# A change to a kernel

A Trainium2 kernel in Tile for eight cores. Each change is traced through the code before it is run; then its result is given, and at the end why.

## The inputs

From the reference program:

~~~python
kernel_name = 'mk_decoder_preln_d1_seqx_r4_030a76'
~~~

The reference program's inputs, by name, type and shape, before any split over the cores:

~~~text
x: bfloat16 [8, 256, 256]
ctx_1024: bfloat16 [8, 77, 256]
L0_attn_Wq: bfloat16 [256, 256]
L0_attn_Wk: bfloat16 [256, 256]
L0_attn_Wv: bfloat16 [256, 256]
L0_attn_Wo: bfloat16 [256, 256]
L0_xattn_Wq: bfloat16 [256, 256]
L0_xattn_bq: bfloat16 [256]
L0_xattn_Wk: bfloat16 [256, 256]
L0_xattn_bk: bfloat16 [256]
L0_xattn_Wv: bfloat16 [256, 256]
L0_xattn_bv: bfloat16 [256]
L0_xattn_Wo: bfloat16 [256, 256]
L0_xattn_bo: bfloat16 [256]
L0_ffn_w1: bfloat16 [1024, 256]
L0_ffn_conv_w: bfloat16 [1024, 1, 3]
L0_ffn_conv_b: bfloat16 [1024]
L0_ffn_w2: bfloat16 [256, 1024]
~~~

## The kernel

This version passes the check below.

~~~python
import concourse.bass as bass
import concourse.tile as tile
from concourse import mybir
from concourse.kernels.custom_comms.mesh import tile_mesh_allgather_device
from concourse.replica_groups import PhysicalAddress, get_dma_mask_from_physical, logical_to_physical_core_id
ALU = mybir.AluOpType
ACT = mybir.ActivationFunctionType
AX = mybir.AxisListType
BF = mybir.dt.bfloat16
FH = mybir.dt.float16
F32 = mybir.dt.float32
P = 128
H = 16
NORM_LO, NORM_HI = 5.0, 3.0e4
DEN_LO, DEN_HI = 1e-30, 1e20
def input_shard_spec():
    b = (("core_a", "core_b", "hbm"), None, None)
    return {"x": b, "ctx_1024": b, "L0_ffn_w1": b[:2], "L0_ffn_w2": (None, b[0]), "L0_ffn_conv_w": b}
def kernel(tc, ins, outs):
    nc = tc.nc
    out = outs[0]
    V, S, G, T = nc.vector, nc.scalar, nc.gpsimd, nc.tensor
    GROUPS = [list(range(8))]
    with (
        tc.sbuf_pool(name="sb", bufs=1) as sb,
        tc.sbuf_pool(name="wk", bufs=2) as wk,
        tc.psum_pool(name="px", bufs=2) as px,
        tc.psum_pool(name="pu", bufs=2) as pu,
        tc.psum_pool(name="pm", bufs=2) as pm,
        tc.manual_schedule(engines={mybir.EngineType.PE, mybir.EngineType.Activation, mybir.EngineType.DVE}),
    ):
        def pmt(shape, dt=F32):
            return pm.tile(shape, dt, name="m")
        cache = {}
        def once(shape, dt, name):
            if name not in cache:
                cache[name] = sb.tile(shape, dt, name=name)
            return cache[name]
        xs = sb.tile([P, 2, 256], BF, name="xs")
        nc.sync.dma_start(out=xs[:, 0], in_=ins["x"][0, 0:P])
        nc.scalar.dma_start(out=xs[:, 1], in_=ins["x"][0, P:2 * P])
        wn = sb.tile([P, 3, 2, 256], BF, name="wn")
        for i, nm in enumerate(["L0_attn_Wq", "L0_attn_Wk", "L0_attn_Wv"]):
            nc.sync.dma_start(out=wn[:, i], in_=ins[nm].rearrange("(t p) d -> p t d", p=P))
        w1s = sb.tile([P, 256], BF, name="w1s")
        nc.sync.dma_start(out=w1s[:], in_=ins["L0_ffn_w1"][:, :])
        w2s = sb.tile([P, 2, P], BF, name="w2s")
        nc.sync.dma_start(out=w2s[:], in_=ins["L0_ffn_w2"].rearrange("(t p) j -> p t j", p=P))
        ctx = sb.tile([P, 256], BF, name="ctx")
        nc.sync.dma_start(out=ctx[0:77, :], in_=ins["ctx_1024"][0])
        won = sb.tile([P, 2, 256], BF, name="won")
        nc.sync.dma_start(out=won[:], in_=ins["L0_attn_Wo"].rearrange("(t p) d -> p t d", p=P))
        xw = {}
        for nm in ["Wk", "Wv", "Wq"]:
            xw[nm] = sb.tile([P, 2, 256], BF, name="x" + nm)
            nc.sync.dma_start(out=xw[nm][:], in_=ins["L0_xattn_" + nm].rearrange("(t p) d -> p t d", p=P))
        xb = sb.tile([1, 4, 256], BF, name="xb")
        for i, nm in enumerate(["bq", "bk", "bv", "bo"]):
            nc.sync.dma_start(out=xb[:, i], in_=ins["L0_xattn_" + nm].rearrange("(a d) -> a d", a=1))
        wop = sb.tile([P, 8, 256], BF, name="wop")
        for j in range(4):
            nc.sync.dma_start(out=wop[32 * j:32 * j + 32], in_=ins["L0_xattn_Wo"].rearrange("(l r) d -> r l d", r=32))
        cb = sb.tile([P, 512], BF, name="cb")
        for j in range(4):
            nc.sync.dma_start(out=cb[32 * j:32 * j + 1, :], in_=ins["L0_ffn_conv_b"][512 * (j % 2):512 * (j % 2) + 512].rearrange("(a d) -> a d", a=1))
        eps = sb.tile([P, 1], F32, name="eps")
        V.memset(eps[:], 1e-5)
        idb = sb.tile([P, P], BF, name="idb")
        V.memset(idb[:], 0.0)
        G.affine_select(out=idb[:], in_=idb[:], compare_op=ALU.not_equal, fill=1.0, base=0,
                        pattern=[[-1, P]], channel_multiplier=1)
        cw = sb.tile([P, 3], BF, name="cw")
        nc.gpsimd.dma_start(out=cw[:], in_=ins["L0_ffn_conv_w"].rearrange("p a k -> p (a k)"))
        junk = sb.tile([P, 1], F32, name="junk")
        S.activation(out=junk[:], in_=eps[:], func=ACT.Sqrt)
        dz = sb.tile([P, 512], BF, name="dz")
        V.memset(dz[:], 0.0)
        def warm(n, pool=None):
            d = pmt([P, 512]) if pool is None else pool.tile([P, 512], F32, name="u" if pool is pu else "x")
            for i in range(n):
                T.matmul(d[:], lhsT=dz[:, 0:P], rhs=dz[:], start=True, stop=True,
                         skip_group_check=True)
        warm(7)
        F = sb.tile([P, 2, 2, H, 32], FH, name="F")
        V.memset(F[:], 0.0)
        G.memset(F[:, :, 0, :, 17:19], 1.0)
        G.memset(F[:, :, 1, :, 18:19], 1.0)
        onesr = sb.tile([P, 256], BF, name="onesr")
        V.memset(onesr[:], 1.0)
        negone = sb.tile([P, 1], F32, name="negone")
        V.memset(negone[:], -1.0)
        sqs = [sb.tile([P, 2 * H, 17], F32, name=f"sq{t}") for t in range(2)]
        for t in range(2):
            G.memset(sqs[t][:, :, 16:17], -1.0)
        nhalf = sb.tile([P, 1], F32, name="nhalf")
        V.memset(nhalf[:], -0.5)
        off = sb.tile([P, 1], F32, name="off")
        V.memset(off[:], -1536.0)
        poff = sb.tile([P, 1], F32, name="poff")
        V.memset(poff[:], 1536.0)
        pm1 = sb.tile([P, 2], F32, name="pm1")
        V.memset(pm1[:, 0:1], 1.0)
        V.memset(pm1[:, 1:2], -1.0)
        idh = sb.tile([P, P], FH, name="idh")
        G.tensor_copy(out=idh[:], in_=idb[:])
        onesf = sb.tile([P, P], F32, name="onesf")
        G.memset(onesf[:], 1.0)
        vn = sb.tile([P, 2, H, 17], BF, name="vn")
        G.memset(vn[:, :, :, 16:17], 1.0)
        wkp = sb.tile([P, 2, H, 32], BF, name="wkp")
        G.memset(wkp[:], 0.0)
        bqp = sb.tile([1, 2, H, 32], BF, name="bqp")
        G.memset(bqp[:], 0.0)
        v2 = sb.tile([P, H, 17], BF, name="v2")
        G.memset(v2[:, :, 16:17], 1.0)
        wqp = sb.tile([P, 2, H, 32], BF, name="wqp")
        xqT = sb.tile([P, 2, 258], FH, name="xqT")
        for c in (0, 257):
            G.memset(xqT[:, :, c:c + 1], 0.0)
        msk = sb.tile([P, 4, 4, 17], BF, name="msk")
        G.memset(msk[:], 0.0)
        for j in range(4):
            G.memset(msk[32 * j:32 * j + 32, :, j, :], -1.0)
        kv0 = sb.tile([P, 272], BF, name="kv0")
        G.memset(kv0[:], 0.0)
        dg = sb.tile([P, 3, P], BF, name="dg")
        def stats(src, nm):
            mv = once([P, 2, 2], F32, "mv" + nm)
            st = once([P, 2, 6], F32, "st" + nm)
            for t in range(2):
                V.bn_stats(out=st[:, t], in_=src[t])
            for t in range(2):
                V.bn_aggr(out=mv[:, t], in_=st[:, t])
            return mv
        def inv_std(mv, nm):
            sd = once([P, 2], F32, "sd" + nm)
            S.activation(out=sd[:], in_=mv[:, :, 1], func=ACT.Sqrt, bias=eps[:])
            rs = once([P, 2], F32, "rs" + nm)
            V.reciprocal(out=rs[:], in_=sd[:])
            return rs
        mva = stats([xs[:, 0], xs[:, 1]], "a")
        rsa = inv_std(mva, "a")
        xh = sb.tile([P, 2, 256], BF, name="xh")
        for t in range(2):
            V.tensor_scalar(out=xh[:, t], in0=xs[:, t], scalar1=mva[:, t, 0:1], scalar2=rsa[:, t:t + 1],
                            op0=ALU.subtract, op1=ALU.mult)
        def transpose_rows(src, ident):
            ps = [pmt([P, 256], src.dtype) for _ in range(2)]
            for t in range(2):
                for b in range(2):
                    T.transpose(out=ps[b][:, t * P:(t + 1) * P], in_=src[:, t, b * P:(b + 1) * P], identity=ident[:])
            return ps
        wT = sb.tile([P, 2, 768], BF, name="wT")
        def weight_T(i):
            ps = pmt([P, 2, 256], BF)
            for dt in range(2):
                for ot in range(2):
                    T.transpose(out=ps[:, dt, ot * P:ot * P + P], in_=wn[:, i, ot, dt * P:(dt + 1) * P], identity=idb[:])
            S.copy(out=wT[:, :, i * 256:(i + 1) * 256], in_=ps[:])
        weight_T(0)
        weight_T(1)
        xT = sb.tile([P, 2, 256], BF, name="xT")
        ps = pu.tile([P, 2, 256], BF, name="u")
        for t in range(2):
            for b in range(2):
                T.transpose(out=ps[:, b, t * P:(t + 1) * P], in_=xh[:, t, b * P:(b + 1) * P], identity=idb[:])
        V.tensor_copy(out=xT[:], in_=ps[:])
        pa = sb.tile([P, 2], F32, name="pa")
        V.tensor_reduce(out=pa[:, 0:1], in_=w1s[:], axis=AX.X, op=ALU.add, apply_absolute_value=True)
        V.tensor_reduce(out=pa[:, 1:2], in_=w2s[:].rearrange("p t j -> p (t j)"), axis=AX.X, op=ALU.add,
                        apply_absolute_value=True)
        pall = sb.tile([P, 8, 2], F32, name="pall")
        tile_mesh_allgather_device(tc, pall[:], pa[:], "R p f -> S p R f", replica_groups=GROUPS)
        am1 = sb.tile([P, 2, 2 * H], F32, name="am1")
        r = sb.tile([P, 2, 2, H], F32, name="r")
        qk_ps = [pu.tile([P, 512], F32, name="u") for _ in range(2)]
        for t in range(2):
            for dt in range(2):
                T.matmul(qk_ps[t][:], lhsT=xT[:, dt, t * P:(t + 1) * P], rhs=wT[:, dt, 0:512], start=dt == 0, stop=dt == 1)
        for t in range(2):
            S.activation(out=sqs[t][:, :, 0:16], in_=qk_ps[t][:].rearrange("p (h e) -> p h e", e=16), func=ACT.Square)
        weight_T(2)
        warm(4, px)
        for t in range(2):
            V.tensor_reduce(out=am1[:, t], in_=sqs[t][:], axis=AX.X, op=ALU.add)
        V.reciprocal(out=r[:].rearrange("p t a h -> p t (a h)"), in_=am1[:])
        for t in range(2):
            qk = qk_ps[t][:].rearrange("p (a h e) -> p a h e", a=2, e=16)
            rb = r[:, t].unsqueeze(3).to_broadcast([P, 2, H, 16])
            V.tensor_tensor(out=F[:, t, 0, :, 0:16], in0=qk[:, 0], in1=rb[:, 0], op=ALU.mult)
            V.scalar_tensor_tensor(out=F[:, t, 1, :, 0:16], in0=qk[:, 1], scalar=-4.0, in1=rb[:, 1], op0=ALU.mult, op1=ALU.mult)
        bad = sb.tile([P, 192], BF, name="bad")
        ones1 = sb.tile([P, 1], BF, name="ones1")
        G.memset(ones1[:], 1.0)
        nf = am1[:].rearrange("p t h -> p (t h)")
        G.tensor_scalar(out=bad[:, 0:64], in0=nf, scalar1=NORM_LO - 1.0, scalar2=None, op0=ALU.is_lt)
        G.tensor_scalar(out=bad[:, 64:128], in0=nf, scalar1=NORM_HI - 1.0, scalar2=None, op0=ALU.is_gt)
        vps = []
        for t in range(2):
            ps = pmt([P, 256])
            for dt in range(2):
                T.matmul(ps[:], lhsT=xT[:, dt, t * P:(t + 1) * P], rhs=wT[:, dt, 512:768], start=dt == 0, stop=dt == 1)
            S.copy(out=vn[:, t, :, 0:16], in_=ps[:].rearrange("p (h e) -> p h e", e=16))
        for dt in range(2):
            G.tensor_copy(out=wkp[:, dt, :, 0:16], in_=xw["Wk"][:, dt].rearrange("p (h e) -> p h e", e=16))
        G.tensor_copy(out=bqp[:, :, :, 0:16], in_=xb[:, 0:2].rearrange("p a (h e) -> p a h e", e=16))
        G.tensor_tensor(out=dg[:], in0=idb[:].unsqueeze(1).to_broadcast([P, 3, P]),
                        in1=cw[:].unsqueeze(2).to_broadcast([P, 3, P]), op=ALU.mult)
        G.memset(wqp[:], 0.0)
        for dt in range(2):
            G.tensor_copy(out=wqp[:, dt, :, 0:16], in_=xw["Wq"][:, dt].rearrange("p (h e) -> p h e", e=16))
        ctxT = sb.tile([P, 2, 77], BF, name="ctxT")
        ps = pmt([P, 2, 78], BF)
        for dt in range(2):
            T.transpose(out=ps[:, dt, 0:77], in_=ctx[0:77, dt * P:(dt + 1) * P], identity=idb[0:77, 0:77])
        S.copy(out=ctxT[:], in_=ps[:, :, 0:77])
        S.activation(out=F[:, :, 0, :, 16], in_=r[:, :, 0], func=ACT.Copy, scale=2.0)
        S.activation(out=F[:, :, 1, :, 16], in_=r[:, :, 1], func=ACT.Copy, scale=2.0, bias=1.0)
        S.activation(out=F[:, :, 1, :, 17], in_=r[:, :, 1], func=ACT.Copy, scale=2.0)
        ps = pmt([P, 2, 4])
        for a in range(2):
            for gi in range(4):
                T.matmul(ps[:, a, gi:gi + 1], lhsT=bqp[:, a, 4 * gi:4 * gi + 4, :].rearrange("p h e -> p (h e)"),
                         rhs=onesr[0:1, 0:1], start=True, stop=True, skip_group_check=True)
        bcol = sb.tile([P, 2, 4], F32, name="bcol")
        S.copy(out=bcol[:], in_=ps[:])
        woT = sb.tile([P, 2, 256], BF, name="woT")
        ps = pmt([P, 2, 256], BF)
        for dt in range(2):
            for ot in range(2):
                T.transpose(out=ps[:, dt, ot * P:ot * P + P], in_=won[:, ot, dt * P:(dt + 1) * P], identity=idb[:])
        S.copy(out=woT[:], in_=ps[:])
        FT = [sb.tile([P, 4, 256], FH, name=f"FT{a}") for a in range(2)]
        def feature_T(ps, a, t, gis):
            for i, gi in enumerate(gis):
                T.transpose(out=ps[a][:, i, t * P:(t + 1) * P],
                            in_=F[:, t, a, 4 * gi:4 * gi + 4, :].rearrange("p h e -> p (h e)"), identity=idh[:])
        def feature_evac(ps, gis):
            V.tensor_copy(out=FT[0][:, gis[0]:gis[-1] + 1], in_=ps[0][:])
            S.copy(out=FT[1][:, gis[0]:gis[-1] + 1], in_=ps[1][:])
        fp0 = [px.tile([P, 1, 256], FH, name="x") for _ in range(2)]
        fp1 = [pmt([P, 1, 256], FH) for _ in range(2)]
        for a in range(2):
            feature_T(fp0, a, 0, [0])
        for a in range(2):
            feature_T(fp0, a, 1, [0])
        for t in range(2):
            for a in range(2):
                feature_T(fp1, a, t, [1])
        feature_evac(fp0, [0])
        feature_evac(fp1, [1])
        def u_mm(pr):
            gi, jj = pr // 2, pr % 2
            u = pu.tile([P, 2, 2, 256], F32, name="u")
            for j2 in range(2):
                j = 2 * jj + j2
                for mt in range(2):
                    T.matmul(u[:, j2, mt], lhsT=FT[1][32 * j:32 * j + 18, gi, mt * P:(mt + 1) * P],
                             rhs=FT[0][32 * j:32 * j + 18, gi, :], start=True, stop=True, skip_group_check=True)
            return u
        zs = {}
        xxs = {}
        def flat(u):
            return u[:].rearrange("p a b n -> p (a b n)")
        def square(pr):
            sq1 = wk.tile([P, 1024], F32, name="sq1")
            S.activation(out=sq1[:], in_=flat(us[pr]), func=ACT.Square, bias=1.0)
            xxs[pr] = sq1
        def clamp(pr):
            xx = wk.tile([P, 1024], FH, name="xx")
            V.tensor_scalar(out=xx[:], in0=xxs[pr][:], scalar1=-1.0, scalar2=0.0, op0=ALU.add, op1=ALU.max)
            xxs[pr] = xx
        def plus1(pr):
            w = wk.tile([P, 1024], F32, name="w", bufs=3)
            V.tensor_scalar(out=w[:], in0=flat(us[pr]), scalar1=0.0, scalar2=1.0, op0=ALU.max, op1=ALU.add)
            ww = wk.tile([P, 1024], F32, name="ww", bufs=3)
            eng = V if pr == 7 else G
            eng.tensor_tensor(out=ww[:], in0=w[:], in1=w[:], op=ALU.mult)
            xxs[pr] = ww
        def root(pr):
            z = wk.tile([P, 2, 2, 256], FH, name="z", bufs=3)
            S.activation(out=flat(z), in_=xxs[pr][:], func=ACT.Sqrt, bias=0.0 if pr in (0, 2, 4) else negone[:])
            zs[pr] = z
        def accum(pr):
            gi, jj = pr // 2, pr % 2
            for j2 in range(2):
                h = 4 * gi + 2 * jj + j2
                for nt in range(2):
                    for mt in range(2):
                        T.matmul(acc[nt][:, h * 17:(h + 1) * 17], lhsT=zs[pr][:, j2, mt, nt * P:(nt + 1) * P],
                                 rhs=vn[:, mt, h, :], start=False, stop=mt == 1, skip_group_check=True)
        us = {0: u_mm(0)}
        us[1] = u_mm(1)
        fp2 = [px.tile([P, 2, 256], FH, name="x") for _ in range(2)]
        for a in range(2):
            for t in range(2):
                feature_T(fp2, a, t, [2, 3])
        square(0)
        plus1(1)
        feature_evac(fp2, [2, 3])
        us[2] = u_mm(2)
        us[3] = u_mm(3)
        kvp = pmt([P, 4, 68])
        for gi in range(4):
            for t in range(2):
                T.matmul(kvp[:, gi], lhsT=F[:, t, 1, 4 * gi:4 * gi + 4, :].rearrange("p h e -> p (h e)"),
                         rhs=vn[:, t, 4 * gi:4 * gi + 4, :].rearrange("p h e -> p (h e)"),
                         start=t == 0, stop=t == 1)
        kvs = sb.tile([P, 4, 68], BF, name="kvs")
        square(2)
        clamp(0)
        plus1(3)
        V.tensor_tensor(out=kv0[:, 0:68], in0=kvp[:, 0], in1=msk[:, 0].rearrange("p j e -> p (j e)"), op=ALU.mult)
        V.tensor_tensor(out=kvs[:, 1:4], in0=kvp[:, 1:4], in1=msk[:, 1:4].rearrange("p g j e -> p g (j e)"), op=ALU.mult)
        root(0)
        us[4] = u_mm(4)
        clamp(2)
        us[5] = u_mm(5)
        acc = [px.tile([P, 272], F32, name="x") for _ in range(2)]
        for nt in range(2):
            for gi in range(4):
                if gi == 0:
                    T.matmul(acc[nt][:], lhsT=FT[0][:, 0, nt * P:(nt + 1) * P], rhs=kv0[:], start=True, stop=False,
                             skip_group_check=True)
                else:
                    T.matmul(acc[nt][:, gi * 68:(gi + 1) * 68], lhsT=FT[0][:, gi, nt * P:(nt + 1) * P],
                             rhs=kvs[:, gi], start=False, stop=False, skip_group_check=True)
        accum(0)
        square(4)
        plus1(5)
        us[6] = u_mm(6)
        root(1)
        clamp(4)
        accum(1)
        plus1(6)
        us[7] = u_mm(7)
        root(2)
        plus1(7)
        accum(2)
        psw = pmt([P, 8, 2])
        T.matmul(psw[:], lhsT=onesf[:], rhs=pall[:], start=True, stop=True)
        ws = sb.tile([P, 2], F32, name="ws")
        V.tensor_reduce(out=ws[:], in_=psw[:].rearrange("p r a -> p a r"), axis=AX.X, op=ALU.add)
        thr = sb.tile([P, 2, 2], F32, name="thr")
        V.tensor_scalar(out=thr[:, 0], in0=ws[:], scalar1=0.5 / 262144.0, scalar2=0.5e-5, op0=ALU.mult, op1=ALU.max)
        V.tensor_scalar(out=thr[:, 1], in0=ws[:], scalar1=-0.5 / 262144.0, scalar2=-0.5e-5, op0=ALU.mult, op1=ALU.min)
        mw = sb.tile([P, 2], F32, name="mw")
        V.tensor_scalar(out=mw[:], in0=ws[:], scalar1=1.0 / 262144.0, scalar2=1e-5, op0=ALU.mult, op1=ALU.max)
        mwn = sb.tile([P, 2], F32, name="mwn")
        G.tensor_tensor(out=mwn[:], in0=mw[:, 0:1].to_broadcast([P, 2]), in1=pm1[:], op=ALU.mult)
        def ternary(w, a, nm):
            hi = sb.tile([P, 256], BF, name="hi" + nm)
            V.tensor_scalar(out=hi[:], in0=w, scalar1=thr[:, 0, a:a + 1], scalar2=None, op0=ALU.is_gt)
            lo = sb.tile([P, 256], BF, name="lo" + nm)
            V.tensor_scalar(out=lo[:], in0=w, scalar1=thr[:, 1, a:a + 1], scalar2=None, op0=ALU.is_lt)
            q = sb.tile([P, 256], BF, name="q" + nm)
            V.tensor_tensor(out=q[:], in0=hi[:], in1=lo[:], op=ALU.subtract)
            return q
        q1 = ternary(w1s[:], 0, "1")
        q2 = ternary(w2s[:].rearrange("p t j -> p (t j)"), 1, "2")
        root(3)
        accum(3)
        root(4)
        accum(4)
        root(5)
        accum(5)
        mine = sb.tile([P, 1024], BF, name="mine")
        warm(3)
        root(7)
        taps = [pmt([P, 384]), pu.tile([P, 384], F32, name="u")]
        for dt in range(2):
            T.matmul(taps[dt][:], lhsT=q1[:, dt * P:(dt + 1) * P], rhs=dg[:].rearrange("p k j -> p (k j)"), start=True, stop=True)
        accum(7)
        root(6)
        accum(6)
        ps = pmt([P, 256], BF)
        for ot in range(2):
            T.transpose(out=ps[:, ot * P:(ot + 1) * P], in_=q2[:, ot * P:(ot + 1) * P], identity=idb[:])
        warm(2, pu)
        for dt in range(2):
            S.copy(out=mine[:, dt * 384:(dt + 1) * 384], in_=taps[dt][:])
        S.copy(out=mine[:, 768:1024], in_=ps[:])
        S.preload_act_table_set("natural_log_exp_and_others")
        wall = sb.tile([P, 8, 1024], BF, name="wall")
        tile_mesh_allgather_device(tc, wall[:], mine[:], "R p f -> S p R f", replica_groups=GROUPS)
        k2T = sb.tile([P, 4, 77], BF, name="k2T")
        kps = pu.tile([P, 4, 77], F32, name="u")
        for gi in range(4):
            for dt in range(2):
                T.matmul(kps[:, gi], lhsT=wkp[:, dt, 4 * gi:4 * gi + 4, :].rearrange("p h e -> p (h e)"),
                         rhs=ctxT[:, dt], start=dt == 0, stop=dt == 1)
        def ctx_evac():
            vps2 = pu.tile([P, 256], F32, name="u")
            for dt in range(2):
                T.matmul(vps2[0:77], lhsT=ctxT[:, dt], rhs=xw["Wv"][:, dt], start=dt == 0, stop=False)
            T.matmul(vps2[0:77], lhsT=onesr[0:1, 0:77], rhs=xb[:, 2], start=False, stop=True)
            for gi in range(4):
                S.activation(out=k2T[:, gi], in_=kps[:, gi], func=ACT.Identity, bias=bcol[:, 1, gi:gi + 1])
            S.copy(out=v2[0:77, :, 0:16], in_=vps2[0:77].rearrange("p (h e) -> p h e", e=16))
        at = sb.tile([P, 2, 256], BF, name="at")
        a3s = [acc[nt][:].rearrange("p (h e) -> p h e", e=17) for nt in range(2)]
        rec1 = [sb.tile([P, H, 1], F32, name=f"rec1{nt}") for nt in range(2)]
        for nt in range(2):
            V.reciprocal(out=rec1[nt][:], in_=a3s[nt][:, :, 16:17])
        for nt in range(2):
            a3, rec = a3s[nt], rec1[nt]
            V.tensor_tensor(out=at[:, nt].rearrange("p (h e) -> p h e", e=16), in0=a3[:, :, 0:16],
                            in1=rec[:].to_broadcast([P, H, 16]), op=ALU.mult)
        xres = [px.tile([P, 256], F32, name="x") for _ in range(2)]
        atT = sb.tile([P, 2, 256], BF, name="atT")
        x1h = sb.tile([P, 2, 256], BF, name="x1h")
        nmr = sb.tile([P, 1], F32, name="nmr")
        negm = sb.tile([P, 1], F32, name="negm")
        rsb = sb.tile([P, 2], F32, name="rsb")
        x1T = sb.tile([P, 2, 256], BF, name="x1T")
        q2T = sb.tile([P, 4, 256], BF, name="q2T")
        def attn_out(then=None):
            ps = transpose_rows(at, idb)
            V.tensor_copy(out=atT[:, 0], in_=ps[0][:])
            S.copy(out=atT[:, 1], in_=ps[1][:])
            for t in range(2):
                T.matmul(xres[t][:], lhsT=idb[:], rhs=xs[:, t], start=True, stop=False, skip_group_check=True)
            for t in range(2):
                for dt in range(2):
                    T.matmul(xres[t][:], lhsT=atT[:, dt, t * P:(t + 1) * P], rhs=woT[:, dt], start=False, stop=dt == 1,
                             skip_group_check=True)
            mvb = stats([xres[0][:], xres[1][:]], "b")
            V.tensor_scalar(out=negm[:], in0=mvb[:, 1, 0:1], scalar1=-1.0, scalar2=None, op0=ALU.mult)
            if then is not None:
                then()
                warm(6, pu)
            S.activation(out=rsb[:], in_=mvb[:, :, 1], func=ACT.Ln, bias=eps[:])
            S.activation(out=rsb[:], in_=rsb[:], func=ACT.Exp, scale=-0.5)
            S.activation(out=nmr[:], in_=rsb[:, 1:2], func=ACT.Copy, scale=negm[:])
            V.tensor_scalar(out=x1h[:, 0], in0=xres[0][:], scalar1=mvb[:, 0, 0:1], scalar2=rsb[:, 0:1],
                            op0=ALU.subtract, op1=ALU.mult)
            S.activation(out=x1h[:, 1], in_=xres[1][:], func=ACT.Identity, scale=rsb[:, 1:2], bias=nmr[:])
            ps = transpose_rows(x1h, idb)
            if then is not None:
                warm(2, pu)
            for dt in range(2):
                cp = V.tensor_copy if dt == 0 else S.copy
                cp(out=x1T[:, dt].rearrange("p (t l b) -> p t l b", b=16, t=2),
                              in_=ps[dt][:].rearrange("p (b l t) -> p t l b", b=16, t=2))
        def queries(gi, ps):
            for dt in range(2):
                T.matmul(ps, lhsT=wqp[:, dt, 4 * gi:4 * gi + 4, :].rearrange("p h e -> p (h e)"),
                         rhs=x1T[:, dt], start=dt == 0, stop=dt == 1)
        def query_bias(gi, ps, act=False):
            if act:
                S.activation(out=q2T[:, gi], in_=ps, func=ACT.Identity, bias=bcol[:, 0, gi:gi + 1])
            else:
                V.tensor_scalar(out=q2T[:, gi], in0=ps, scalar1=bcol[:, 0, gi:gi + 1], scalar2=None, op0=ALU.add)
        attn_out(ctx_evac)
        for gi in range(2):
            ps = pmt([P, 256])[:]
            queries(gi, ps)
            query_bias(gi, ps, gi == 1)
        def scores(i):
            gp, jj = i // 2, i % 2
            u = pu.tile([P, 2, 2, 256], F32, name="u")
            for g2 in range(2):
                gi = 2 * gp + g2
                for j2 in range(2):
                    j = 2 * jj + j2
                    T.matmul(u[0:77, j2, g2], lhsT=k2T[32 * j:32 * j + 16, gi, :],
                             rhs=q2T[32 * j:32 * j + 16, gi, :], start=True, stop=True, skip_group_check=True)
            pt = wk.tile([P, 2, 2, 256], BF, name="pt", bufs=4)
            S.activation(out=pt[0:77], in_=u[0:77], func=ACT.Exp, scale=0.25)
            return pt
        def values(i, pt):
            gp, jj = i // 2, i % 2
            for j2 in range(2):
                for g2 in range(2):
                    h = 4 * (2 * gp + g2) + 2 * jj + j2
                    for nt in range(2):
                        T.matmul(acc2[nt][:, h * 17:(h + 1) * 17], lhsT=pt[0:77, j2, g2, nt * P:(nt + 1) * P],
                                 rhs=v2[0:77, h, :], start=True, stop=True, skip_group_check=True)
        pts = [scores(0)]
        for gi in range(2, 4):
            ps = pmt([P, 256])[:]
            queries(gi, ps)
            query_bias(gi, ps)
        pts.append(scores(1))
        acc2 = [pmt([P, 512]) for _ in range(2)]
        for i in range(4):
            if i + 2 < 4:
                pts.append(scores(i + 2))
            values(i, pts[i])
            for k in range((4, 5, 5, 0)[i]):
                T.matmul(acc2[k % 2][:, 272:512], lhsT=dz[:, 0:P], rhs=dz[:, 0:240], start=True, stop=True,
                         skip_group_check=True)
        pt = pts[3]
        junk4 = sb.tile([P, 1], F32, name="junk4")
        S.activation(out=junk4[0:77], in_=pt[0:77, 1, 1, 0:1], func=ACT.Silu)
        a2 = sb.tile([P, 4, 4, 2, 16], BF, name="a2")
        a3s = [acc2[t][:, 0:272].rearrange("p (j h e) -> p j h e", e=17, j=4) for t in range(2)]
        rec2 = sb.tile([P, 2, 4, 4, 1], F32, name="rec2")
        for t in range(2):
            V.reciprocal(out=rec2[:, t], in_=a3s[t][:, :, :, 16:17])
        warm(6, pu)
        for t in range(2):
            a3, rec = a3s[t], rec2[:, t]
            V.tensor_tensor(out=a2[:, :, :, t].rearrange("p h j e -> p j h e"), in0=a3[:, :, :, 0:16],
                            in1=rec.to_broadcast([P, 4, 4, 16]), op=ALU.mult)
        rf = rec2[:].rearrange("p t a b c -> p (t a b c)")
        G.tensor_scalar(out=bad[:, 128:160], in0=rf, scalar1=DEN_HI, scalar2=None, op0=ALU.is_gt)
        G.tensor_scalar(out=bad[:, 160:192], in0=rf, scalar1=DEN_LO, scalar2=None, op0=ALU.is_lt)
        a2T = sb.tile([P, 8, 4, 16], BF, name="a2T")
        bads = sb.tile([1, 192], F32, name="bads")
        badf = sb.tile([1, 1], F32, name="badf")
        junk3 = sb.tile([P, 1], F32, name="junk3")
        def check():
            badp = pmt([1, 192])
            T.matmul(badp[:], lhsT=ones1[:], rhs=bad[:], start=True, stop=True)
            S.activation(out=bads[:], in_=badp[:], func=ACT.Copy, accum_out=badf[:])
        def xattn_out(then=None):
            ps = pmt([P, 4, P], BF)
            for h4 in range(4):
                T.transpose(out=ps[:, h4], in_=a2[:, h4].rearrange("p j t e -> p (j t e)"), identity=idb[:])
            V.tensor_copy(out=a2T[:].rearrange("p l h b -> p h l b"), in_=ps[:].rearrange("p h (l b) -> p h l b", b=16))
            def step(lhs, rhs, last):
                for j in range(4):
                    T.matmul(xres[j // 2][64 * (j % 2):64 * (j % 2) + 64],
                             lhsT=lhs[32 * j:32 * j + 32].rearrange("p l h b -> p (l h b)"),
                             rhs=rhs[32 * j:32 * j + 32].rearrange("p l d -> p (l d)"), start=False, stop=last,
                             skip_group_check=True)
            if then is not None:
                then()
            for t in range(2):
                T.matmul(xres[t][:], lhsT=onesr[0:1, 0:P], rhs=xb[:, 3], start=False, stop=False, skip_group_check=True)
            if then is not None:
                for l in range(8):
                    step(a2T[:, l:l + 1], wop[:, l:l + 1], l == 7)
            else:
                with tc.For_i(0, 8) as l:
                    V.tensor_copy(out=a2l[:], in_=a2T[:, bass.ds(l, 1)])
                    V.tensor_copy(out=wol[:], in_=wop[:, bass.ds(l, 1)])
                    step(a2l, wol, True)
        xattn_out(check)
        nbad = nc.values_load(badf[:].bitcast(mybir.dt.int32), min_val=0, max_val=2 ** 31 - 1,
                              skip_runtime_bounds_check_because="the bits of a sum of indicators, a float32 >= 0")
        def full():
            for t in range(2):
                ps = pu.tile([P, 512], F32, name="u")
                for dt in range(2):
                    T.matmul(ps[:], lhsT=xT[:, dt, t * P:(t + 1) * P], rhs=wT[:, dt, 0:512], start=dt == 0, stop=dt == 1)
                p4 = ps[:].rearrange("p (a h e) -> p a h e", a=2, e=16)
                S.activation(out=sqs[t][:, :, 0:16], in_=ps[:].rearrange("p (h e) -> p h e", e=16), func=ACT.Square)
                V.tensor_reduce(out=nrm[:, t], in_=sqs[t][:, :, 0:16], axis=AX.X, op=ALU.add)
                V.tensor_copy(out=Ff[:, t, 0, :, 2:18], in_=p4[:, 0])
                V.tensor_scalar(out=Ff[:, t, 1, :, 2:18], in0=p4[:, 1], scalar1=-2.0, scalar2=None, op0=ALU.mult)
                V.tensor_copy(out=Ff[:, t, 0, :, 1], in_=nrm[:, t, 0:H])
                V.tensor_copy(out=Ff[:, t, 1, :, 0], in_=nrm[:, t, H:2 * H])
                V.memset(Ff[:, t, 0, :, 0:1], 1.0)
                V.memset(Ff[:, t, 1, :, 1:2], 1.0)
                V.tensor_scalar(out=omq[:, t], in0=nrm[:, t, 0:H], scalar1=-1.0, scalar2=1.0, op0=ALU.mult, op1=ALU.add)
            V.memset(Ff[:, :, :, :, 18:32], 0.0)
            V.tensor_copy(out=idf[:], in_=idb[:])
            with tc.For_i(0, H) as h:
                V.tensor_copy(out=Fh[:], in_=Ff[:, :, :, bass.ds(h, 1), :].rearrange("p t a h e -> p a t (h e)"))
                for a in range(2):
                    ps = pmt([32, 256])
                    for t in range(2):
                        T.transpose(out=ps[:, t * P:(t + 1) * P], in_=Fh[:, a, t], identity=idf[:])
                    V.tensor_copy(out=FfT[a][:], in_=ps[:])
                fq, fk = FfT
                ps = pu.tile([P, 2, 2, 256], F32, name="u")
                for t in range(2):
                    T.matmul(ps[:, 0, t], lhsT=fq[0:18, t * P:(t + 1) * P], rhs=fk[0:18, :],
                             start=True, stop=True, skip_group_check=True)
                T.matmul(ps[:, 1, 0], lhsT=onesf[0:1, :], rhs=fk[0:1, :], start=True, stop=True,
                         skip_group_check=True)
                V.tensor_scalar(out=dv[:], in0=ps[:, 0], scalar1=0.0, scalar2=2.0, op0=ALU.max, op1=ALU.mult)
                for t in range(2):
                    V.tensor_scalar(out=dn[:, t], in0=ps[:, 1, 0], scalar1=-1.0, scalar2=1.0, op0=ALU.mult, op1=ALU.add)
                    V.tensor_scalar(out=dn[:, t], in0=dn[:, t], scalar1=omq[:, t, bass.ds(h, 1)], scalar2=1e-6,
                                    op0=ALU.mult, op1=ALU.max)
                V.reciprocal(out=dn[:], in_=dn[:])
                V.tensor_tensor(out=dv[:], in0=dv[:], in1=dn[:], op=ALU.mult)
                V.scalar_tensor_tensor(out=dn[:], in0=dv[:], scalar=2.0, in1=dv[:], op0=ALU.add, op1=ALU.mult)
                S.activation(out=dn[:], in_=dn[:], func=ACT.Sqrt)
                V.tensor_tensor(out=dv[:], in0=dv[:], in1=dn[:], op=ALU.add)
                S.activation(out=dv[:], in_=dv[:], func=ACT.Ln, bias=1.0)
                V.tensor_reduce(out=mn[:], in_=dv[:], axis=AX.X, op=ALU.min)
                for t in range(2):
                    S.activation(out=pf[:, t], in_=dv[:, t], func=ACT.Exp, scale=-1.0, bias=mn[:, t:t + 1],
                                 accum_out=sm[:, t:t + 1])
                ps = pmt([P, 2, 256], BF)
                for t in range(2):
                    for mt in range(2):
                        T.transpose(out=ps[:, mt, t * P:(t + 1) * P], in_=pf[:, t, mt * P:(mt + 1) * P], identity=idb[:])
                V.tensor_copy(out=pfT[:], in_=ps[:])
                ps = pmt([P, 2, 16])
                for t in range(2):
                    for mt in range(2):
                        T.matmul(ps[:, t], lhsT=pfT[:, mt, t * P:(t + 1) * P], rhs=vn[:, mt, bass.ds(h, 1), 0:16].rearrange("p h e -> p (h e)"),
                                 start=mt == 0, stop=mt == 1, skip_group_check=True)
                V.reciprocal(out=sm[:], in_=sm[:])
                for t in range(2):
                    V.tensor_scalar(out=at[:, t, bass.ds(16 * h, 16)], in0=ps[:, t], scalar1=sm[:, t:t + 1], scalar2=None,
                                    op0=ALU.mult)
            attn_out()
            for gi in range(4):
                ps = pmt([P, 256])[:]
                queries(gi, ps)
                query_bias(gi, ps)
            with tc.For_i(0, 4) as gi:
                V.tensor_copy(out=k2g[:], in_=k2T[:, bass.ds(gi, 1)].rearrange("p g n -> p (g n)"))
                with tc.For_i(0, 2) as nt:
                    V.tensor_copy(out=q2g[:], in_=q2T[:, bass.ds(gi, 1), bass.ds(nt * P, P)].rearrange("p g n -> p (g n)"))
                    for jj in range(2):
                        ps = pu.tile([P, 2, 512], F32, name="u")
                        for j2 in range(2):
                            r0 = 32 * (2 * jj + j2)
                            T.matmul(ps[:, j2, 0:77], lhsT=q2g[r0:r0 + 16, :],
                                     rhs=k2g[r0:r0 + 16, :], start=True, stop=True, skip_group_check=True)
                        V.tensor_reduce(out=mn[:], in_=ps[:, :, 0:77], axis=AX.X, op=ALU.max)
                        V.tensor_scalar(out=mn[:], in0=mn[:], scalar1=-0.25, scalar2=None, op0=ALU.mult)
                        for j2 in range(2):
                            S.activation(out=pf[:, j2, 0:77], in_=ps[:, j2, 0:77], func=ACT.Exp, scale=0.25,
                                         bias=mn[:, j2:j2 + 1], accum_out=sm[:, j2:j2 + 1])
                        ps = pmt([P, 2, P], BF)
                        for j2 in range(2):
                            T.transpose(out=ps[0:77, j2], in_=pf[:, j2, 0:77], identity=idb[:])
                        V.tensor_copy(out=pfT[0:77, :, 0:P], in_=ps[0:77])
                        V.reciprocal(out=sm[:], in_=sm[:])
                        ps = pmt([P, 2, 16])
                        for j2 in range(2):
                            j = 2 * jj + j2
                            T.matmul(ps[:, j2], lhsT=pfT[0:77, j2, 0:P], rhs=v2[0:77, bass.ds(4 * gi + j, 1), 0:16].rearrange("p h e -> p (h e)"), start=True, stop=True,
                                     skip_group_check=True)
                            V.tensor_scalar(out=a2[:, j, bass.ds(gi, 1), bass.ds(nt, 1)].rearrange("p g t e -> p (g t e)"), in0=ps[:, j2], scalar1=sm[:, j2:j2 + 1], scalar2=None,
                                            op0=ALU.mult)
            xattn_out()
            S.activation(out=junk3[:], in_=eps[:], func=ACT.Silu)
        Ff = sb.tile([P, 2, 2, H, 32], F32, name="Ff")
        Fh = sb.tile([P, 2, 2, 32], F32, name="Fh")
        a2l = sb.tile([P, 1, 4, 16], BF, name="a2l")
        wol = sb.tile([P, 1, 256], BF, name="wol")
        q2g = sb.tile([P, P], BF, name="q2g")
        k2g = sb.tile([P, 77], BF, name="k2g")
        FfT = [sb.tile([32, 256], F32, name=f"FfT{a}") for a in range(2)]
        idf = sb.tile([P, P], F32, name="idf")
        nrm = sb.tile([P, 2, 2 * H], F32, name="nrm")
        omq = sb.tile([P, 2, H], F32, name="omq")
        dv = sb.tile([P, 2, 256], F32, name="dv")
        dn = sb.tile([P, 2, 256], F32, name="dn")
        mn = sb.tile([P, 2], F32, name="mn")
        sm = sb.tile([P, 2], F32, name="sm")
        pf = sb.tile([P, 2, 256], BF, name="pf")
        pfT = sb.tile([P, 2, 256], BF, name="pfT")
        with tc.If(nbad > 0):
            full()
        mvc = sb.tile([P, 2, 2], F32, name="mvc")
        stc = sb.tile([P, 6], F32, name="stc")
        V.bn_stats(out=stc[:], in_=xres[0][:])
        V.bn_aggr(out=mvc[:, 0], in_=stc[:])
        x3 = sb.tile([P, 256], BF, name="x3")
        S.activation(out=x3[:], in_=xres[1][:], func=ACT.Copy, scale=1.0 / 256.0, accum_out=mvc[:, 1, 0:1])
        d = pu.tile([P, 512], F32, name="u")
        for i in range(9):
            T.matmul(d[:], lhsT=dz[:, 0:P], rhs=x3[:].unsqueeze(1).to_broadcast([P, 2, 256]), start=True, stop=True,
                     skip_group_check=True)
        x4 = sb.tile([P, 256], F32, name="x4")
        xd = sb.tile([P, 2, 256], F32, name="xd")
        x2s = sb.tile([P, 2, 256], F32, name="x2s")
        am = sb.tile([P, 2], F32, name="am")
        V.tensor_scalar(out=xd[:, 0], in0=xres[0][:], scalar1=mvc[:, 0, 0:1], scalar2=None, op0=ALU.subtract)
        S.activation(out=xd[:, 1], in_=xres[1][:], func=ACT.Identity, scale=-1.0, bias=mvc[:, 1, 0:1])
        S.activation(out=x4[:], in_=xd[:, 1], func=ACT.Square, scale=1.0 / 16.0, accum_out=mvc[:, 1, 1:2])
        for t in (1, 0):
            S.copy(out=x2s[:, t], in_=xres[t][:])
            V.tensor_reduce(out=am[:, t:t + 1], in_=xd[:, t], axis=AX.X, op=ALU.max, apply_absolute_value=True)
        V.tensor_scalar(out=am[:], in0=am[:], scalar1=1e-5 * 1e-5 ** 0.5, scalar2=1.0 / 127.0, op0=ALU.max, op1=ALU.mult)
        sc = sb.tile([P, 2], F32, name="sc")
        V.reciprocal(out=sc[:], in_=am[:])
        ve = sb.tile([P, 2], F32, name="ve")
        G.tensor_scalar(out=ve[:], in0=mvc[:, :, 1], scalar1=1e-5, scalar2=None, op0=ALU.add)
        rsc = sb.tile([P, 2], F32, name="rsc")
        G.tensor_tensor(out=rsc[:], in0=ve[:], in1=nhalf[:].to_broadcast([P, 2]), op=ALU.pow)
        G.tensor_tensor(out=rsc[:], in0=rsc[:], in1=mwn[:], op=ALU.mult)
        xr16 = sb.tile([P, 2, 256], FH, name="xr16")
        xq = sb.tile([P, 2, 256], FH, name="xq")
        for t in range(2):
            V.tensor_scalar(out=xr16[:, t], in0=xd[:, t], scalar1=sc[:, t:t + 1], scalar2=1536.0, op0=ALU.mult, op1=ALU.add)
        deq = sb.tile([P, 2], F32, name="deq")
        V.tensor_tensor(out=deq[:], in0=rsc[:], in1=am[:], op=ALU.mult)
        for t in range(2):
            V.tensor_scalar(out=xq[:, t], in0=xr16[:, t], scalar1=1536.0, scalar2=deq[:, t:t + 1], op0=ALU.subtract, op1=ALU.mult)
        w1v = wall[:, :, 0:768].rearrange("p r (d k j) -> p r d k j", d=2, k=3)
        hps = [[pu.tile([P, 512], F32, name="u") for _ in range(2)],
               [px.tile([P, 512], F32, name="x"), px.tile([P, 256], F32, name="x"), pmt([P, 256])]]
        cols = [((0, 512), (512, 1024)), ((0, 512), (512, 768), (768, 1024))]
        hs = [sb.tile([P, 1024], F32, name=f"hs{t}") for t in range(2)]
        hq = [sb.tile([P, 1024], FH, name=f"hq{t}") for t in range(2)]
        hqT = [sb.tile([P, 8, P], BF, name=f"hqT{t}") for t in range(2)]
        a2h = [sb.tile([P, 3], F32, name=f"a2h{t}") for t in range(2)]
        am2 = [sb.tile([P, 2], F32, name=f"am2{t}") for t in range(2)]
        sc2 = [sb.tile([P, 1], F32, name=f"sc2{t}") for t in range(2)]
        fs = [sb.tile([P, 1], F32, name=f"fs{t}") for t in range(2)]
        own = [sb.tile([P, 256], BF, name=f"y{t}") for t in range(2)]
        ys = [[own[0][:]], [own[1][:, c * P:(c + 1) * P] for c in range(2)]]
        def up_mm(t, hf):
            o = hps[t][hf][:]
            lo, hi = cols[t][hf]
            n = 0
            for dt in range(2):
                for k in range(3):
                    n += 1
                    T.matmul(o, lhsT=xqT[:, dt, t * P + k:t * P + k + P], rhs=w1v[:, lo // P:hi // P, dt, k],
                             start=False, stop=n == 6, skip_group_check=True)
        def silu(t, hf):
            lo, hi = cols[t][hf]
            S.activation(out=hs[t][:, lo:hi], in_=hps[t][hf][:], func=ACT.Silu)
        def rowmax(t, hf):
            lo, hi = cols[t][hf]
            V.tensor_reduce(out=a2h[t][:, hf:hf + 1], in_=hs[t][:, lo:hi], axis=AX.X, op=ALU.max, apply_absolute_value=True)
        def scales(t):
            n = len(cols[t])
            V.tensor_scalar(out=am2[t][:, 0:1], in0=a2h[t][:, n - 1:n], scalar1=am2[t][:, 1:2], scalar2=1.0 / 127.0,
                            op0=ALU.max, op1=ALU.mult)
            V.reciprocal(out=sc2[t][:], in_=am2[t][:, 0:1])
        def out_scale(t):
            S.activation(out=fs[t][:], in_=am2[t][:, 0:1], func=ACT.Copy, scale=mw[:, 1:2])
        def quant(t, lo, hi, act):
            if act is None:
                G.tensor_scalar(out=hq[t][:, lo:hi], in0=hs[t][:, lo:hi], scalar1=sc2[t][:], scalar2=1536.0,
                                op0=ALU.mult, op1=ALU.add)
            elif act:
                S.activation(out=hq[t][:, lo:hi], in_=hs[t][:, lo:hi], func=ACT.Identity, scale=sc2[t][:], bias=poff[:])
            else:
                V.tensor_scalar(out=hq[t][:, lo:hi], in0=hs[t][:, lo:hi], scalar1=sc2[t][:], scalar2=1536.0,
                                op0=ALU.mult, op1=ALU.add)
        def turn(t, hf, pool=None):
            ps = pmt([P, 4, P], FH) if pool is None else pool.tile([P, 4, P], FH, name="u")
            for j in range(4):
                T.transpose(out=ps[:, j], in_=hq[t][:, (4 * hf + j) * P:(4 * hf + j + 1) * P], identity=idh[:])
            return ps
        def evac(t, hf, ps, act):
            if act:
                S.activation(out=hqT[t][:, 4 * hf:4 * hf + 4], in_=ps[:], func=ACT.Identity, bias=off[:])
            else:
                V.tensor_scalar(out=hqT[t][:, 4 * hf:4 * hf + 4], in0=ps[:], scalar1=-1536.0, scalar2=None, op0=ALU.add)
        def down(t, lo, hi, po=None, js=range(8)):
            po = pu.tile([P, hi - lo], F32, name="u") if po is None else po
            for j in js:
                T.matmul(po[:], lhsT=hqT[t][:, j], rhs=wall[:, j, 768 + lo:768 + hi], start=j == 0, stop=j == 7)
            return po
        def finish(y, t, lo, hi, po):
            V.scalar_tensor_tensor(out=y, in0=po[:], scalar=fs[t][:], in1=x2s[:, t, lo:hi], op0=ALU.mult, op1=ALU.add)
        for r0, t, hf, lo in ((0, 0, 0, 0), (32, 0, 1, 0), (64, 1, 0, 0), (96, 1, 1, 0)):
            w = cols[t][hf][1] - cols[t][hf][0]
            T.matmul(hps[t][hf][:], lhsT=onesr[r0:r0 + 1, 0:P], rhs=cb[r0:r0 + 1, lo:lo + w], start=True, stop=False, skip_group_check=True)
        ps = transpose_rows(xq, idh)
        V.tensor_copy(out=xqT[:, 0, 1:257], in_=ps[0][:])
        S.copy(out=xqT[:, 1, 1:257], in_=ps[1][:])
        T.matmul(hps[1][2][:], lhsT=onesr[32:33, 0:P], rhs=cb[32:33, 256:512], start=True, stop=False, skip_group_check=True)
        for t in range(2):
            for hf in range(len(cols[t])):
                up_mm(t, hf)
        silu(0, 0)
        rowmax(0, 0)
        silu(0, 1)
        V.tensor_scalar(out=am2[0][:, 1:2], in0=a2h[0][:, 0:1], scalar1=1e-5, scalar2=None, op0=ALU.max)
        rowmax(0, 1)
        scales(0)
        silu(1, 0)
        out_scale(0)
        quant(0, 0, 512, False)
        quant(0, 512, 1024, None)
        p0 = turn(0, 0)
        rowmax(1, 0)
        p1 = turn(0, 1, pu)
        silu(1, 1)
        silu(1, 2)
        rowmax(1, 1)
        G.tensor_scalar(out=am2[1][:, 1:2], in0=a2h[1][:, 0:1], scalar1=a2h[1][:, 1:2], scalar2=1e-5, op0=ALU.max, op1=ALU.max)
        evac(0, 0, p0, False)
        rowmax(1, 2)
        evac(0, 1, p1, True)
        scales(1)
        po = down(0, 0, 256)
        quant(1, 0, 512, False)
        quant(1, 512, 1024, True)
        out_scale(1)
        p0 = turn(1, 0)
        p1 = [pmt([P, 2, P], FH), px.tile([P, 2, P], FH, name="x")]
        for j in range(4):
            T.transpose(out=p1[j // 2][:, j % 2], in_=hq[1][:, (4 + j) * P:(5 + j) * P], identity=idh[:])
        finish(ys[0][0], 0, 0, 256, po)
        evac(1, 0, p0, False)
        S.activation(out=hqT[1][:, 4:6], in_=p1[0][:], func=ACT.Identity, bias=off[:])
        V.tensor_scalar(out=hqT[1][:, 6:8], in0=p1[1][:], scalar1=-1536.0, scalar2=None, op0=ALU.add)
        po = [down(1, c * P, c * P + P, js=range(4)) for c in range(2)]
        for c in range(2):
            down(1, c * P, c * P + P, po[c], range(4, 8))
            finish(ys[1][c], 1, c * P, c * P + P, po[c])
        DIES = ((0, 4), (4, 8))
        ev = [[sb.tile([P, hi - max(lo, 1), 256], BF, name=f"ev{t}{d}") for d, (lo, hi) in enumerate(DIES)] for t in range(2)]
        ov = out.rearrange("r (t p) d -> t p r d", p=P)
        with tc.collective(replica_groups=GROUPS, shared_outs=[e[:] for p in ev for e in p], sems=4) as cc:
            for arm in tc.SwitchCoreId([mybir.EngineType.Pool, mybir.EngineType.SP], n=128):
                rank = arm.logical % 8
                phys = lambda r: logical_to_physical_core_id(arm.logical - rank + r, trn_type=nc.trn_type)
                mask = lambda r: get_dma_mask_from_physical(phys(r), phys(0))
                if rank:
                    to = PhysicalAddress.from_phys(phys(0))
                    d = int(rank >= 4)
                    for t in range(2):
                        w = 256 // len(ys[t])
                        for c, y in enumerate(ys[t]):
                            cc.remote_dma(ev[t][d][:, rank - max(DIES[d][0], 1), c * w:(c + 1) * w], y, remote_sem=cc.sems[2 * t + d],
                                          pid=to.pnc, routing_id=to.rid, dma_engine_mask=mask(rank))
                else:
                    cc.wait_entry_barrier(synchronizes=[e[:] for p in ev for e in p])
                    for t in range(2):
                        nc.sync.dma_start(out=ov[t][:, 0], in_=own[t][:])
                        for d, (lo, hi) in enumerate(DIES):
                            cc.wait_inc(cc.sems[2 * t + d], len(ys[t]) * sum(mask(r).bit_count() for r in range(max(lo, 1), hi)),
                                        acquire=[ev[t][d][:]])
                            nc.sync.dma_start(out=ov[t][:, max(lo, 1):hi], in_=ev[t][d][:])
~~~

## The check

Each version is built for the chip and then run in the instruction-level simulator with its race detector on. The run must end, and the outputs must be finite and agree with the reference within bounds. A version can fail by a data race, a semaphore race, a deadlock, NaN or inf, wrong values, a read of memory that it has not written, or a refusal by the build. The simulator fills memory that was never written with NaN and refuses most reads of bytes that still belong to an earlier tile. Tile gives a tile its slot at its first write; tiles of one tag take their slots in the order in which the code first writes them, while other ready work may be reordered; a deadlock over slots is found when the kernel is built. The race detector takes semaphore waits and drains, with what follows from them, as order. Queue order serves between TensorE's matmuls and transposes, except in the row-tile case below; on another engine it does not order a compute instruction's write after an earlier compute instruction's read, whatever the distance. It also counts as data races, when nothing orders them, two engines on one PSUM bank and 32-partition quadrant, reads included; two matmuls from different row tiles of one tiling mode into one bank and quadrant; and two Pool instructions in which different Q7 cores both read or both write the same 16 partitions, the cores being counted from each operand's start partition. A wait on an engine's compute instruction covers its earlier compute instructions. Most reads of SBUF or PSUM bytes last written under another tensor's name are refused, padding included.

## Change 1, to the kernel above

~~~diff
--- before.py
+++ after.py
@@ -659,7 +659,7 @@
         x3 = sb.tile([P, 256], BF, name="x3")
         S.activation(out=x3[:], in_=xres[1][:], func=ACT.Copy, scale=1.0 / 256.0, accum_out=mvc[:, 1, 0:1])
         d = pu.tile([P, 512], F32, name="u")
-        for i in range(9):
+        for i in range(8):
             T.matmul(d[:], lhsT=dz[:, 0:P], rhs=x3[:].unsqueeze(1).to_broadcast([P, 2, 256]), start=True, stop=True,
                      skip_group_check=True)
         x4 = sb.tile([P, 256], F32, name="x4")
@@ -675,17 +675,16 @@
         V.tensor_scalar(out=am[:], in0=am[:], scalar1=1e-5 * 1e-5 ** 0.5, scalar2=1.0 / 127.0, op0=ALU.max, op1=ALU.mult)
         sc = sb.tile([P, 2], F32, name="sc")
         V.reciprocal(out=sc[:], in_=am[:])
-        ve = sb.tile([P, 2], F32, name="ve")
-        G.tensor_scalar(out=ve[:], in0=mvc[:, :, 1], scalar1=1e-5, scalar2=None, op0=ALU.add)
         rsc = sb.tile([P, 2], F32, name="rsc")
-        G.tensor_tensor(out=rsc[:], in0=ve[:], in1=nhalf[:].to_broadcast([P, 2]), op=ALU.pow)
+        G.tensor_scalar(out=rsc[:], in0=mvc[:, :, 1], scalar1=1e-5, scalar2=-0.5, op0=ALU.add, op1=ALU.pow)
         G.tensor_tensor(out=rsc[:], in0=rsc[:], in1=mwn[:], op=ALU.mult)
         xr16 = sb.tile([P, 2, 256], FH, name="xr16")
         xq = sb.tile([P, 2, 256], FH, name="xq")
+        deq = sb.tile([P, 2], F32, name="deq")
         for t in range(2):
             V.tensor_scalar(out=xr16[:, t], in0=xd[:, t], scalar1=sc[:, t:t + 1], scalar2=1536.0, op0=ALU.mult, op1=ALU.add)
-        deq = sb.tile([P, 2], F32, name="deq")
-        V.tensor_tensor(out=deq[:], in0=rsc[:], in1=am[:], op=ALU.mult)
+            if t == 0:
+                V.tensor_tensor(out=deq[:], in0=rsc[:], in1=am[:], op=ALU.mult)
         for t in range(2):
             V.tensor_scalar(out=xq[:, t], in0=xr16[:, t], scalar1=1536.0, scalar2=deq[:, t:t + 1], op0=ALU.subtract, op1=ALU.mult)
         w1v = wall[:, :, 0:768].rearrange("p r (d k j) -> p r d k j", d=2, k=3)
~~~

### Trace

1. Hunks in order.
   - Loop bound 9 to 8: one fewer matmul into `d` (tag "u" of `pu`, [P, 512] F32, one bank); same operands `dz`, `x3`.
   - `ve` and its `G.tensor_scalar` go; the `G.tensor_tensor` with `nhalf` and `ALU.pow` goes; one `G.tensor_scalar` writes `rsc` from `mvc[:, :, 1]` with `add` 1e-5, then `pow` -0.5.
   - `deq` is declared before the `xr16` loop, and its `V.tensor_tensor` runs inside that loop at t == 0.

2. Loop of 8. Trips i = 0, 4 and 7 each write all 512 columns of `d[:]` with `start=True, stop=True`, so each overwrites and none needs another's sum. Does anything read `d`? No later printed line does; the next writers of tag "u" are `hps[0][0]` and `hps[0][1]`. The tile is still first written at i = 0, before those, so the slot rotation is unchanged. The matmuls sit in one TensorE queue at full 128 rows, with no row tiles. The dropped trip was filler, and the remaining eight still follow the `x3` write by the same read dependency.

3. New Pool instruction, legality. `G.tensor_scalar(out=rsc[:], in0=mvc[:, :, 1], scalar1=1e-5, scalar2=-0.5, op0=ALU.add, op1=ALU.pow)`: in0 is F32 in SBUF (`mvc` comes from `sb`), shape [P, 2] at step 2; out is [P, 2] F32 in SBUF. Pool cannot touch PSUM, and neither operand is there. Two immediates with two ops already appear on this engine in `quant(..., None)` (`mult`, `add`), and `ALU.pow` on Pool appears in the removed `tensor_tensor`. Is the pair `add`/`pow` in one tensor_scalar accepted? The Trainium skill does not say. The printed code shows both the form and the operator on Pool, though not together, so this stays as a small residual risk.

4. Value. Old: ve = var + 1e-5, then ve to the power -0.5. New: op0 gives var + 1e-5 and op1 raises that to -0.5, with the operand order in ^ scalar, as in the old in0 ^ in1. With var = 1 the result is about 0.999995 in both. The base is at least 1e-5, because `mvc[:, 0, 1]` is a `bn_aggr` variance and `mvc[:, 1, 1]` is the accumulator of squares scaled by 1/16 (sum/256). No NaN arises from a negative base.

5. Who writes `mvc[:, :, 1]` before the read? For t = 0 it is `V.bn_aggr(out=mvc[:, 0], in_=stc[:])`; for t = 1 it is `S.activation(out=x4[:], ..., accum_out=mvc[:, 1, 1:2])`. Both precede in program order under the same tile name, so Tile puts waits from VectorE and ScalarE on the Pool instruction. The old `ve` line made the same read.

6. `rsc` in place: the next line multiplies `rsc` by `mwn` into `rsc`. Can the Pool cores interfere? Both instructions start at partition 0 over all 128, so core k reads just its own 16 partitions. The dependency through the tile also gets Tile's semaphore. `mwn` was written by Pool much earlier from `mw` and `pm1`. No unordered access is left.

7. Moved `deq`. VectorE runs in written order under `manual_schedule`: xr16[0], deq, xr16[1], xq[0], xq[1]. Could deq's wait on Pool close a cycle? Pool's `rsc` needs `mvc`, whose last writer is the `x4` activation, needing `xd[:, 1]` from ScalarE and `xres[1]`. None needs `xr16[:, 1]` or anything later on VectorE. Both copies into `x2s` and both `am` reductions are written earlier. VectorE stalls at worst, then proceeds.

8. `deq` operands: `rsc` [P, 2] and `am` [P, 2], both SBUF from partition 0, so no quadrant mismatch arises. `am` is final after its `max`/`mult` line, and `sc` has already read it. At t = 0 the whole of `deq` is written, both columns; at t = 1 the guard skips it, so nothing rewrites it. `xq` reads `deq[:, 0:1]` and `deq[:, 1:2]` afterwards, a VectorE read-after-write that Tile tracks.

9. Leftovers: no printed line names `ve` after the removal. `nhalf` is still memset but never read; a tile with a writer only is still released by Tile. SBUF use falls by 8 bytes per partition before padding.

10. Weighing: the changes keep the arithmetic, drop one filler matmul, shorten a Pool chain and move one VectorE operation earlier. The riskiest new access is the fused Pool read of `mvc[:, :, 1]`, closed by the earlier `accum_out=mvc[:, 1, 1:2]` write that Tile makes it wait for. The remaining doubt is a build refusal of `add` with `pow` on Pool, which no printed line suggests. The forecast is a pass.

Verdict before the run: it passes the check (chance of passing: 89 in 100).

### Result

The version was refused by the build.

~~~text
AssertionError: tensor_scalar on nc.gpsimd: op0=add and op1=pow must each be one of bypass, add, subtract, mult, max, min, is_equal, is_gt, is_ge, is_le, is_lt, the Pool engine's TENSOR_SCALAR op set (neuron-cc: NCC_IXCG966 "Instruction engine check failed (Pool)"; a bit-vector op pair is a Vector-engine-only form there, NCC_IBIR766). not_equal and the bit-vector ops run on nc.vector.tensor_scalar; divide, pow, mod and abs_max on neither engine's tensor_scalar
~~~

## Trying a fix

The message refuses a `tensor_scalar` on `nc.gpsimd` with op0=add and op1=pow. Only the new `rsc` line has that pair. `add` is in the listed Pool set and `pow` is not, so the pairing that step 3 doubts is not the issue: `pow` is refused in any `tensor_scalar`, on VectorE too. The removed line took the power by `tensor_tensor`, a form that the starting version built with. A repair can supply the sum as a tensor, and then the power through that form with `nhalf`. The sum may run on VectorE, in the written queue after `sc`, so the Pool chain stays one instruction shorter, as the change wanted. No other printed `tensor_scalar` uses `pow`; the other Pool ones use `mult`, `add`, `max`, `is_lt` and `is_gt`.

~~~diff
--- before.py
+++ after.py
@@ -676,6 +676,8 @@
         sc = sb.tile([P, 2], F32, name="sc")
         V.reciprocal(out=sc[:], in_=am[:])
+        ve = sb.tile([P, 2], F32, name="ve")
+        V.tensor_scalar(out=ve[:], in0=mvc[:, :, 1], scalar1=1e-5, scalar2=None, op0=ALU.add)
         rsc = sb.tile([P, 2], F32, name="rsc")
-        G.tensor_scalar(out=rsc[:], in0=mvc[:, :, 1], scalar1=1e-5, scalar2=-0.5, op0=ALU.add, op1=ALU.pow)
+        G.tensor_tensor(out=rsc[:], in0=ve[:], in1=nhalf[:].to_broadcast([P, 2]), op=ALU.pow)
         G.tensor_tensor(out=rsc[:], in0=rsc[:], in1=mwn[:], op=ALU.mult)
         xr16 = sb.tile([P, 2, 256], FH, name="xr16")
~~~

Both forms build in the starting version, and the values are the same: variance plus 1e-5, to the power -0.5. The new risk is VectorE waiting for the `x4` accumulator before `ve`; that activation needs only `xd[:, 1]` and earlier work, so no cycle arises. `deq` waits for Pool, which now waits for `ve`, written earlier on VectorE. Tile tracks both crossings. `ve` takes back its few bytes of SBUF. A second hidden fault is unlikely. Chance of passing: 94 in 100.

The patched version passed the check.

The run confirms that the refusal is gone and that the check's bounds and race detector accept `ve` on VectorE; the patched version was not run on a chip. The patch cures the fault. It gives up the single fused instruction and adds a VectorE one that waits for the `x4` accumulator. The bound of 8 and the earlier `deq` passed only together with it, so neither is proven alone. The printed code shows no other place to mend.

## Why change 1 failed

The deciding rule comes from the message: each op of a Pool `tensor_scalar` must be in that instruction's own set, whatever another instruction on the same engine accepts. What protected these lines before was the split into two instructions: an `add` alone with `scalar2=None`, then `pow` as the `op` of a `tensor_tensor` whose exponent came from the tile `nhalf`.

On a chip. The build refuses this version, so no program exists and nothing reaches a chip.

The trace in hindsight. Step 3 went wrong. It asked the right question, "Is the pair `add`/`pow` in one tensor_scalar accepted?", then left it as "a small residual risk". It joined two separate facts, a two-op tensor_scalar in `quant(..., None)` and `ALU.pow` in `tensor_tensor`, as though an operator legal in one instruction were legal in another. It also misread the first: that call has `scalar1=sc2[t][:]`, a tile operand, so only its 1536.0 is an immediate, and no Pool tensor_scalar of the starting version takes two immediates. Step 10 added that "no printed line suggests" a refusal.

The printed code did hold a hint: the starting version spent an extra tile `ve`, a constant tile `nhalf` filled with -0.5, and a second Pool instruction on what one tensor_scalar with immediates would have done. That was evidence, not proof.

The value check in step 4 and the order checks in steps 5 to 8 bear on a program that was never built. The patched version keeps the arithmetic of step 4 and the place of `deq` from step 7, and it passed. The tile `nhalf`, which step 9 finds unread, is read again there.

To carry over. When a change fuses two instructions into one `tensor_scalar`, check each op against the op set of that instruction on its engine: `pow` accepted in a Pool `tensor_tensor` says nothing about `tensor_scalar`, where the message refuses it on Pool and on VectorE alike, and a passing kernel that holds a constant in a tile where an immediate would do is a reason to suspect a limit.
